# A change to a kernel

A Trainium2 kernel in raw Bass. Each change is traced through the code before it is run; then its result is given, and at the end why.

## The inputs

The reference program's inputs, by name, type and shape:

~~~text
L0_attn_x: float32 [2, 1024, 128]
L0_attn_w_qkv: float32 [128, 3072]
L0_attn_w_out: float32 [1024, 128]
L0_attn_b_out: float32 [128]
L0_attn_logit_scale: float32 [16, 1, 1]
L0_ffn_Wr: float32 [128, 8]
L0_ffn_W1: float32 [8, 128, 512]
L0_ffn_b1: float32 [8, 512]
L0_ffn_W2: float32 [8, 512, 128]
L0_ffn_b2: float32 [8, 128]
L0_c: float32 [2, 128]
L0_wmod: float32 [128, 768]
L1_attn_w_qkv: float32 [128, 3072]
L1_attn_w_o: float32 [1024, 128]
L1_attn_log_p: float32 [16, 1, 1]
L1_attn_log_a: float32 [16, 1, 1]
L1_attn_w1: float32 [32, 32]
L1_attn_b1: float32 [32]
L1_attn_w2: float32 [32, 16]
L1_attn_b2: float32 [16]
L1_ffn_router_weight: float32 [32, 128]
L1_ffn_e_score_correction_bias: float32 [32]
L1_ffn_gate_up_proj: float32 [32, 128, 128]
L1_ffn_down_proj: float32 [32, 128, 64]
L1_ffn_shared_gate: float32 [256, 128]
L1_ffn_shared_up: float32 [256, 128]
L1_ffn_shared_down: float32 [128, 256]
L1_c: float32 [2, 128]
L1_wmod: float32 [128, 768]
~~~

## The kernel

This version passes the check below. Parts that the changes do not touch are left out, as marked.

~~~python
from contextlib import ExitStack
import concourse.bass as bass
import numpy as np
from concourse import mybir
F32 = mybir.dt.float32
F16 = mybir.dt.float16
ALU = mybir.AluOpType
ACT = mybir.ActivationFunctionType
AX = mybir.AxisListType
P = 128
B = 2
N = 1024
D = 128
H = 16
DH = 64
NT = N // P
TT = B * NT
T = B * N
NP = H // 2
INNER = H * DH
BANK = 512
EXP_ROOM = 70.0
NEG = -1.0e30
E0, F0, CAP0 = 8, 512, int(T * 1.25 / 8)
E1, I1, SI, CAP1, TOP1 = 32, 64, 256, 256, 8
class Core:
    def __init__(self, nc, ctx, ins):
        self.nc, self.ctx, self.ins, self.named, self.count = nc, ctx, ins, {}, 0
    def sbuf(self, c, name, shape, dtype=F32):
        self.count += 1
        return c.enter_context(self.nc.sbuf_tensor(f"{name}_{self.count}", shape, dtype))
    def psum(self, c, name, width, dtype=F32):
        self.count += 1
        return c.enter_context(self.nc.psum_tensor(f"{name}_{self.count}", [P, width], dtype))
    def signals(self, names):
        out = []
        for n in names.split():
            if n not in self.named:
                self.named[n] = self.ctx.enter_context(self.nc.semaphore(n))
            out.append(self.named[n])
        return out
# ... lines 42 to 134 left out
def layer_norm(core, X, xT, ident, expo, shift, scale, bias_row=None, loads=None):
# ... lines 136 to 198 left out
def project_qkv(core, layer, b, xT, w_qkv, qT, kT, V, ident, extra, q_dram=None,
# ... lines 200 to 206 left out
    with ExitStack() as c:
# ... lines 208 to 212 left out
        U = [core.psum(c, "qkv_u", INNER) for _ in range(2)]
        Vp = core.psum(c, "qkv_v", INNER)
        Z = core.psum(c, "qkv_z", INNER)
        made, squared, ready = (q_made, k_made), (squared_q, squared_k), (q_ready, k_ready)
        T_made, T_out, dst = (qT_made, kT_made), (qT_out, kT_out), (qT, kT)
# ... lines 218 to 238 left out
        def _(pe):
            def project(t, j):
                pe.wait_ge(ready[j], t + 1)
                for h in range(2):
                    at = j * INNER + h * BANK
                    last = nc.tensor.matmul(U[j][:, h * BANK:(h + 1) * BANK], xs[:, :], w_qkv[:, at:at + BANK],
                                            start=True, stop=True)
                last.then_inc(made[j], 1)
            def project_v(t):
                pe.wait_ge(v_out, 2 * t + 2)
                for h in range(2):
                    at = 2 * INNER + h * BANK
# ... lines 251 to 253 left out
            def transpose(t, j):
                if j == 0:
                    pe.wait_ge(kT_out, 2 * t + 2)
                else:
                    pe.wait_ge(qT_out, 2 * t + 2)
                pe.wait_ge(ready[j], t + 2)
                for a in range(NP):
                    last = nc.tensor.transpose(Z[:, a * P:(a + 1) * P], qk[j][:, a * P:(a + 1) * P], ident[:, :])
                last.then_inc(T_made[j], 1)
# ... lines 263 to 268 left out
            with pe.Fori(1, NT) as t:
                pe.wait_ge(x_copied, t + 1)
                project(t, 0)
                transpose(t - 1, 0)
                project_v(t)
                project(t, 1)
# ... lines 275 to 278 left out
        def _(act):
            def square(t, j):
                act.wait_ge(made[j], t + 1)
                act.wait_ge(ready[j], t + 1)
                nc.scalar.activation(sq[j][:, :], U[j][:, :], ACT.Square).then_inc(squared[j], 1)
            def root(t, j):
                act.wait_ge(inverted, 2 * t + j + 1)
                nc.scalar.activation(rn[j][:, :], rn[j][:, :], ACT.Sqrt).then_inc(rooted, 1)
            def move_v(t):
                act.wait_ge(v_made, t + 1)
                for j in range(2):
                    nc.scalar.activation(V[:, bass.ds(t, 1), j * (H // 2):(j + 1) * (H // 2), :],
                                         Vp[:, j * BANK:(j + 1) * BANK].rearrange("p (a h d) -> p a h d", a=1, d=DH),
# ... lines 292 to 302 stand in the diff
                if follows:
                    move_T(t - 1, 0)
                if layer == 0:
                    root(t, 0)
                move_v(t)
                if layer == 0:
# ... lines 309 to 311 left out
                if layer == 0:
# ... lines 313 to 321 left out
        def _(dve):
            def normalize(t, j, first):
                n = 2 * t + j
                dve.wait_ge(squared[j], t + 1)
                nc.vector.tensor_reduce(rn[j][:, :], heads(sq[j]), axis=AX.X, op=ALU.add).then_inc(dve_step, 1)
                dve.wait_ge(dve_step, 5 * t + 3 * j + 1)
                nc.vector.tensor_scalar(rn[j][:, :], rn[j][:, :], 1e-24, None, op0=ALU.max).then_inc(dve_step, 1)
                dve.wait_ge(dve_step, 5 * t + 3 * j + 2)
                if j == 0:
                    nc.vector.reciprocal(rn[j][:, :], rn[j][:, :]).then_inc(dve_step, 1)
                    dve.wait_ge(dve_step, 5 * t + 3)
                    nc.vector.tensor_tensor(rn[j][:, :], rn[j][:, :], extra[:, :], op=ALU.mult).then_inc(inverted, 1)
                else:
                    nc.vector.reciprocal(rn[j][:, :], rn[j][:, :]).then_inc(inverted, 1)
                dve.wait_ge(rooted, n + 1)
                if not first:
                    dve.wait_ge(T_made[j], t)
                nc.vector.tensor_tensor(heads(qk[j]), heads(U[j]), rn[j][:, :].unsqueeze(2).to_broadcast([P, H, DH]),
                                        op=ALU.mult).then_inc(ready[j], 1)
            def rotate(t, j, first):
# ... lines 342 to 346 left out
                half = DH // 2
# ... lines 348 to 378 left out
    (s_made, exp_made, acc_step, sum_made, inv_made, pv_made, oT_out, y_made, y_scaled, x_done) = core.signals(
        "s_made exp_made acc_step sum_made inv_made pv_made oT_out y_made y_scaled x_done")
    core.clear_signals()
    RING, KB = 5, N // P
    groups = [(half, a) for half in range(N // BANK) for a in range(NP)]
# ... lines 384 to 389 left out
        oT = core.sbuf(c, "ca_oT", [P, NP, N])
        yg = core.sbuf(c, "ca_yg", [P, 4, D])
        S = [core.psum(c, "ca_s", 2 * BANK) for _ in range(2)]
        O = [core.psum(c, "ca_o", BANK) for _ in range(2)]
# ... lines 394 to 401 left out
            def scores(n):
                g, kb = steps[n]
                half, a = groups[g]
                if n >= 2:
                    pe.wait_ge(exp_made, n - 1)
                for s in range(2):
                    r = slice(DH * s, DH * s + DH)
                    last = nc.tensor.matmul(S[n % 2][:, s * BANK:(s + 1) * BANK], kT[r, a, kb * P:(kb + 1) * P],
                                            qT[r, a, half * BANK:(half + 1) * BANK], start=True, stop=True)
                last.then_inc(s_made, 1)
            def values(n):
                g, kb = steps[n]
                half, a = groups[g]
                pe.wait_ge(exp_made, n + 1)
                if kb == 0 and g >= 2:
                    pe.wait_ge(oT_out, g - 1)
                for s in range(2):
                    last = nc.tensor.matmul(O[g % 2][DH * s:DH * s + DH, :], V[:, kb, 2 * a + s, :],
                                            probs[n % RING][:, s * BANK:(s + 1) * BANK], start=(kb == 0), stop=(kb == KB - 1))
                last.then_inc(pv_made, 1)
# ... lines 422 to 429 left out
            def project(half):
                pe.wait_ge(oT_out, NP * (half + 1))
                if half:
                    pe.wait_ge(y_scaled, half)
                for t in range(4):
                    for a in range(NP):
                        at = half * BANK + t * P
                        last = nc.tensor.matmul(Y[:, t * D:(t + 1) * D], oT[:, a, at:at + P], w_out[:, a, :],
                                                start=(a == 0), stop=(a == NP - 1))
                last.then_inc(y_made, 1)
# ... lines 440 to 477 left out
            def normalize(g):
                half, a = groups[g]
                dve.wait_ge(inv_made, 2 * g + 2)
                dve.wait_ge(pv_made, KB * g + KB)
                nc.vector.tensor_tensor(oT[:, a, half * BANK:(half + 1) * BANK], O[g % 2][:, :], inv[:, :], op=ALU.mult).then_inc(oT_out, 1)
            def residual(half):
                dve.wait_ge(y_made, half + 1)
                if half:
                    dve.wait_ge(x_done, half)
                nc.vector.tensor_tensor(yg[:, :, :], Y[:, :].rearrange("p (t d) -> p t d", d=D),
                                        gate[:, b, :].unsqueeze(1).to_broadcast([P, 4, D]), op=ALU.mult).then_inc(y_scaled, 1)
                dve.wait_ge(y_scaled, half + 1)
                rows = X[:, b * NT + 4 * half:b * NT + 4 * half + 4, :]
                nc.vector.tensor_tensor(rows, rows, yg[:, :, :], op=ALU.add).then_inc(x_done, 1)
# ... lines 492 to 603 left out
def experts_first(core, X, xT, wts_dram, ident, gate_fm, loads):
    nc, ins = core.nc, core.ins
    FC, RING = F0 // P, 4
    (base_in, w_in0, w_in1, base_made, h_made, g_made, gw_made, down_made, y_out, yT_made, x_done) = core.signals(
        "base_in w_in0 w_in1 base_made h_made g_made gw_made down_made y_out yT_made x_done")
    core.clear_signals()
    w_in = (w_in0, w_in1)
    NJ = T // BANK
    U = NJ * FC
# ... lines 613 to 644 left out
            def hidden(s, k, n):
                j, f = divmod(k, FC)
                pe.wait_ge(g_made, n + k + 1)
                nc.tensor.matmul(Hp[k % RING][:, :], W1[s][:, f * P:(f + 1) * P], xT[:, j * BANK:(j + 1) * BANK],
                                 start=True, stop=True).then_inc(h_made, 1)
# ... lines 650 to 702 left out
        rows = X[:, 4 * j:4 * j + 4, :]
        nc.vector.tensor_tensor(rows, rows, back[j][:, :].rearrange("p (t d) -> p t d", d=D), op=ALU.add).then_inc(x_done, 1)
def prepare_second(core, ident, raw, raw_in, guT, dnT, rwT, sgT, suT, sdT):
# ... lines 706 to 708 left out
    NPAIR = E1 // 2
    with ExitStack() as c:
        gu, dn, rw, sg, su, sd = raw
        Z = [core.psum(c, "z", BANK) for _ in range(4)]
        block = c.enter_context(nc.Block())
        batches = []
# ... lines 715 to 753 left out
        bias = core.sbuf(c, "bias", [P, E1])
# ... lines 755 to 838 left out
def experts_second(core, X, xT, wts_dram, ident, gate_fm, guT, dnT, sgT, suT, sdT):
# ... lines 840 to 844 left out
    NJ, NPAIR, LIMIT, R = T // BANK, E1 // 2, 7.0, 2
    with ExitStack() as c:
# ... lines 847 to 853 left out
        units = [(m, j) for m in range(-2, NPAIR) for j in range(NJ)]
# ... lines 855 to 863 left out
        def _(pe):
# ... lines 865 to 873 left out
            def down(n):
# ... lines 875 to 877 left out
                nc.tensor.matmul(Y[j][:, :], wd, h[n % R][:, :], start=(m == -2), stop=(m == NPAIR - 1),
                                 skip_group_check=True).then_inc(down_made, 1)
# ... lines 880 to 884 left out
            for j in range(NJ):
                pe.wait_ge(y_out, j + 1)
                for t in range(4):
                    at = j * BANK + t * P
# ... lines 889 to 891 left out
        def _(dve):
# ... lines 893 to 918 left out
            dve.wait_ge(down_made, len(units))
            add_transposed(nc, dve, X, Y, yT, Gp + Up, gate_fm, y_out, yT_made, x_done)
        @block.scalar
        def _(act):
            for n in range(len(units)):
                act.wait_ge(g_cut, n + 1)
                if n >= R:
                    act.wait_ge(prod_made, n - R + 1)
# ... lines 927 to 933 stand in the diff
TILES = [i for m in range(NT // 2) for i in (NT // 2 - 1 - m, NT // 2 + m)]
ROW = N + P
def load_kerple(core, sp, loaded, par, b1, b2, w1k, kron1, kron2, hid_tab, score_tab):
    nc, ins = core.nc, core.ins
    w1, w2 = ins["L1_attn_w1"], ins["L1_attn_w2"]
    with nc.allow_non_contiguous_dma(reason="a few small weights"):
        for q in range(QQ):
            cols = slice(HID * q, HID * (q + 1))
            for a in range(QA):
                lo = 64 * a + H * q
                sp.dma_start(kron1[a][lo:lo + H, cols], w1[0:H, :]).then_inc(loaded, 16)
            sp.dma_start(w1k[H * q:H * (q + 1), cols], w1[H:2 * H, :]).then_inc(loaded, 16)
            sp.dma_start(kron2[cols, H * q:H * (q + 1)], w2).then_inc(loaded, 16)
            sp.dma_start(b1[cols, :], ins["L1_attn_b1"].rearrange("(m a) -> m a", a=1)).then_inc(loaded, 16)
        for r in range(P // H):
            rows = slice(H * r, H * (r + 1))
            sp.dma_start(par[rows, 0:1], ins["L1_attn_log_p"].rearrange("h a c -> h (a c)")).then_inc(loaded, 16)
            sp.dma_start(par[rows, 1:2], ins["L1_attn_log_a"].rearrange("h a c -> h (a c)")).then_inc(loaded, 16)
            sp.dma_start(b2[rows, 0:1], ins["L1_attn_b2"].rearrange("(h a) -> h a", a=1)).then_inc(loaded, 16)
    sp.dma_start(hid_tab[:, :], ins["const_dist"]).then_inc(loaded, 16)
    sp.dma_start(score_tab[:, :], ins["const_mask"]).then_inc(loaded, 16)
def kerple_tables(core, loaded, par, b1, b2, w1k, kron1, kron2, hid_tab, score_tab):
    nc = core.nc
    act_step, dve_step, tab_made, multiplied, done = core.signals("act_step dve_step tab_made multiplied done")
    core.clear_signals()
    with ExitStack() as c:
# ... lines 960 to 965 left out
        def _(dve):
# ... lines 967 to 976 left out
            nc.vector.scalar_tensor_tensor(score_tab[:, :], dist[:, :], b2[:, 0:1], sign[:, :], op0=ALU.add, op1=ALU.add).then_inc(done, 1)
            dve.wait_ge(multiplied, 1)
            dve.wait_ge(done, 1)
            nc.vector.tensor_scalar(hid_tab[:, :], ps[:, 0:TABLE], b1[:, 0:1], None, op0=ALU.add).then_inc(done, 1)
        @block.scalar
        def _(act):
            act.wait_ge(dve_step, 1)
            nc.scalar.activation(ex[:, :], ab[:, :], ACT.Exp, scale=-1.0).then_inc(act_step, 1)
            act.wait_ge(act_step, 1)
            nc.scalar.activation(ex[:, :], ex[:, :], ACT.Ln, bias=1.0).then_inc(act_step, 1)
            act.wait_ge(dve_step, 2)
            nc.scalar.activation(dist[:, :], dist[:, :], ACT.Ln, scale=par[:, 1:2], bias=1.0).then_inc(act_step, 1)
        @block.tensor
        def _(pe):
            pe.wait_ge(tab_made, 1)
            for at in range(0, TABLE, BANK):
# ... lines 993 to 1018 stand in the diff
        esum = core.sbuf(c, "esum", [P, NG])
        yg = core.sbuf(c, "yg", [P, D])
        PS = core.psum(c, "ps", 8 * BANK)
        bank = lambda n: PS[:, n * BANK:(n + 1) * BANK]
        block = c.enter_context(nc.Block())
        rows = arena[:, :].rearrange("p (g j) -> p g j", g=NG)
# ... lines 1025 to 1214 stand in the diff
                dve.wait_ge(h_made, n + 1)
# ... lines 1216 to 1250 stand in the diff
                    dve.wait_ge(x_done, k)
                nc.vector.tensor_tensor(yg[:, :], y[:, 0:D], gate[:, b, :], op=ALU.mult).then_inc(x_step, 1)
# ... lines 1253 to 1292 stand in the diff
    return {
        "const_dist": np.abs(behind).astype(np.float32),
        "const_mask": np.where(behind < 0, NEG, 0.0).astype(np.float32),
        "const_cos": tiles(np.cos(angle)),
        "const_sin": tiles(np.sin(angle)),
        "const_reset_e": reset_e,
        "const_ident": np.eye(P, dtype=np.float32),
        "const_tri": np.triu(np.ones((P, P), np.float32)),
        "const_reset": reset,
        "const_rev": np.arange(E0, 0, -1, dtype=np.float32)[None],
    }
def program(nc, ins, out, stages="01234"):
    with ExitStack() as ctx:
        core = Core(nc, ctx, ins)
        sb = lambda n, s: core.sbuf(ctx, n, s)
        kerple_in, weights_in, raw_in, q_stored = (ctx.enter_context(nc.semaphore(n))
                                                   for n in ("kerple_in", "weights_in", "raw_in", "q_stored"))
        X = sb("X", [P, TT, D])
        xT = sb("xT", [P, T])
        ident = sb("ident", [P, P])
        expo = sb("expo", [P, 1])
        mod = sb("mod", [P, 2, 6, B])
        gate = sb("gate", [P, 2, B, D])
        rows = sb("rows", [P, B, D])
        tri, ones = sb("tri", [P, P]), sb("ones", [P, P])
        q_dram = nc.dram_tensor("queries", (P, NP, N), F32, kind="Internal").ap()
        wts_dram = nc.dram_tensor("expert_weights", (E1, T), F32, kind="Internal").ap()
        modulation(core, X, ident, tri, ones, expo, mod, gate, rows)
        if "0" in stages:
            with ExitStack() as c:
                sc = lambda n, s: core.sbuf(c, n, s)
                w_qkv = sc("w_qkv", [P, 3 * INNER])
                w_out = sc("w_out", [P, NP, D])
                hscale = sc("hscale", [P, H])
                room = sc("exp_shift", [P, NP])
                def load_weights(sp):
                    sp.dma_start(w_qkv[:, :], ins["L0_attn_w_qkv"]).then_inc(weights_in, 16)
                    sp.dma_start(w_out[:, :, :], ins["L0_attn_w_out"].rearrange("(j p) d -> p j d", p=P)).then_inc(weights_in, 16)
                    sp.dma_start(hscale[:, :], ins["L0_attn_logit_scale"].rearrange("h a c -> (a c) h").to_broadcast([P, H])).then_inc(weights_in, 16)
                layer_norm(core, X, xT, ident, expo, mod[:, 0, 0, :], mod[:, 0, 1, :], rows, load_weights)
                qT, kT = (sc(n, [P, NP, N]) for n in ("qT", "kT"))
                V = sc("V", [P, NT, H, DH])
                clipped, scaled, room_step = core.signals("clipped scaled room_step")
                core.clear_signals()
                with nc.Block() as block:
                    @block.vector
                    def _(dve):
                        dve.wait_ge(weights_in, 48)
                        nc.vector.tensor_scalar(hscale[:, :], hscale[:, :], float(np.float32(np.log(1.0 / 0.01))), None, op0=ALU.min).then_inc(clipped, 1)
# ... lines 1342 to 1356 left out
        with ExitStack() as outer:
            sc = lambda n, s: core.sbuf(outer, n, s)
            kron1 = [sc("kron1", [P, P]) for _ in range(QA)]
            kron2, w1k = sc("kron2", [P, 64]), sc("w1k", [P, P])
            par, b2, b1 = sc("par", [P, 2]), sc("kb2", [P, 2]), sc("kb1", [P, 1])
            hid_tab, score_tab = sc("hid_tab", [P, TABLE]), sc("score_tab", [P, TABLE])
# ... lines 1363 to 1375 left out
            if "2" in stages:
# ... lines 1377 to 1381 left out
                with ExitStack() as c:
                    arena = core.sbuf(c, "arena", [P, NG * ROW])
                    kT = core.sbuf(c, "kT", [P, NP, N])
                    V = core.sbuf(c, "V", [P, NT, H, DH])
                    w_out = core.sbuf(c, "w_out", [P, NP, D])
                    qs = core.sbuf(c, "qs", [P, NP, P])
                    cos = core.sbuf(c, "cos", [P, NT, DH // 2])
                    sin = core.sbuf(c, "sin", [P, NT, DH // 2])
                    qT = arena[:, 0:NP * N].rearrange("p (a n) -> p a n", a=NP)
                    w_qkv = arena[:, NP * N:NP * N + 3 * INNER]
# ... lines 1392 to 1394 left out
                    def load_all_weights(sp):
                        load_weights(sp)
                        sp.dma_start(cos[:, :, :], ins["const_cos"]).then_inc(weights_in, 16)
                        sp.dma_start(sin[:, :, :], ins["const_sin"]).then_inc(weights_in, 16)
                        sp.dma_start(w_out[:, :, :], ins["L1_attn_w_o"].rearrange("(j p) d -> p j d", p=P)).then_inc(weights_in, 16)
                    layer_norm(core, X, xT, ident, expo, mod[:, 1, 0, :], mod[:, 1, 1, :], None, load_all_weights)
                    kerple_tables(core, *kerple)
                    for b in range(B):
# ... lines 1403 to 1409 stand in the diff
                dnT = core.sbuf(c, "dnT", [P, E1 // 2, D])
                rwT = core.sbuf(c, "rwT", [P, E1])
                sgT, suT = core.sbuf(c, "sgT", [P, SI]), core.sbuf(c, "suT", [P, SI])
                sdT = core.sbuf(c, "sdT", [P, 2, D])
                with ExitStack() as c2:
                    gu = core.sbuf(c2, "gu", [P, E1, D])
# ... lines 1416 to 1427 left out
                    layer_norm(core, X, xT, ident, expo, mod[:, 1, 3, :], mod[:, 1, 4, :], None, load_raw)
                    prepare_second(core, ident, (gu, dn, rw, sg, su, sd), raw_in, guT, dnT, rwT, sgT, suT, sdT)
# ... lines 1430 to 1433 left out
        with nc.Block() as block:
            @block.sync
            def _(sp):
                sp.dma_start(out.rearrange("b (t p) d -> p (b t) d", p=P), X[:, :, :]).then_inc(stored, 16)
# ... lines 1438 to 1448 left out
~~~

## The check

Each version is built for the chip and then run in the instruction-level simulator with its race detector on. The run must end, and the outputs must be finite and agree with the reference within bounds. A version can fail by a data race, a semaphore race, a deadlock, NaN or inf, wrong values, a read of memory that it has not written, or a refusal by the build. The simulator fills memory that was never written with NaN and refuses most reads of bytes that still belong to an earlier tile.

## Change 1, to the kernel above

~~~diff
--- before.py
+++ after.py
@@ -292,11 +292,15 @@
                                          ACT.Copy).then_inc(v_out, 1)
             def move_T(t, j):
                 act.wait_ge(T_made[j], t + 1)
-                z = Z[:, :].rearrange("p (a q) -> p a q", q=P)
-                half = z.shape[1] // 2
+                half = NP // 2
                 for s in range(2):
-                    nc.scalar.activation(dst[j][:, half * s:half * s + half, bass.ts(t, P)], z[:, half * s:half * s + half, :],
-                                         ACT.Copy).then_inc(T_out[j], 1)
+                    to, z = dst[j][:, half * s:half * s + half, bass.ts(t, P)], Z[:, s * BANK:(s + 1) * BANK]
+                    if layer == 1 and j == 0:
+                        to = to.rearrange("p a (r g) -> p a g r", g=NG)
+                        z = z.rearrange("p (a g r) -> p a g r", a=half, g=NG)
+                    else:
+                        z = z.rearrange("p (a q) -> p a q", a=half)
+                    nc.scalar.activation(to, z, ACT.Copy).then_inc(T_out[j], 1)
             def tile(t, follows):
                 if layer == 0:
                     square(t, 0)
@@ -927,7 +931,7 @@
                 nc.scalar.activation(a[n % R][:, :], g[n % R][:, :], ACT.Silu).then_inc(silu_made, 1)
 NG = 16
 QA, QQ = 2, 4
-ORIGIN = N - P + P // 2 + NG
+ORIGIN = N
 TABLE = ORIGIN + P
 HID = 2 * H
 QR = P // NG
@@ -993,26 +997,59 @@
                 w = min(BANK, TABLE - at)
                 last = nc.tensor.matmul(ps[:, at:at + w], w1k[0:64, :], dist[0:64, at:at + w], start=True, stop=True)
             last.then_inc(multiplied, 1)
-def refined_attention(core, b, X, arena, kT, V, w_out, ident, gate, qs, q_stored, q_dram, kron1, kron2, hid_tab, score_tab):
+def refined_attention(core, b, X, arena, kT, V, w_out, ident, gate, qs, q_stored, q_dram, kron1, kron2, hid_tab, score_tab, spare):
     nc = core.nc
-    SLOTS = 6
-    LAG = 4
-    f_in = core.signals("f_in0 f_in1 f_in2 f_in3 f_in4 f_in5")
-    (q_in, s_made, s_out_act, s_out_dve, h_made, hid_made, gelu_made, r_made, kerple_added, f_made, max_step,
+    SLOTS, LAG = 5, 3
+    f_in = core.signals("f_in0 f_in1")
+    (q_in, s_made, s_out_act, s_out_dve, h_made, hid_made, gelu_made, r_made, padded, kerple_added, f_made, max_step,
      max_made, p_made, inverted, p_normed, z_made, z_out, pv_made, oT_out, y_made, x_step, x_done) = core.signals(
-        "q_in s_made s_out_act s_out_dve h_made hid_made gelu_made r_made kerple_added f_made max_step "
+        "q_in s_made s_out_act s_out_dve h_made hid_made gelu_made r_made padded kerple_added f_made max_step "
         "max_made p_made inverted p_normed z_made z_out pv_made oT_out y_made x_step x_done")
     core.clear_signals()
     length = [(i + 1) * P for i in TILES]
     base = [0 if k % 2 == 0 else ROW - length[k] for k in range(NT)]
-    units = [(k, g, at, min(BANK, length[k] - at)) for k in range(NT) for g in range(NG) for at in range(0, length[k], BANK)]
-    first_unit = [next(n for n, u in enumerate(units) if u[0] == k) for k in range(NT)] + [len(units)]
-    per_batch = [NG // 4 if length[k] > BANK else NG // 2 if length[k] > BANK - P else NG for k in range(NT)]
-    batch_units = [per_batch[k] * -(-length[k] // BANK) for k in range(NT)]
-    z_lag = [batch_units[k] + LAG + 2 for k in range(NT)]
-    last_batch = [first_unit[k + 1] - batch_units[k] for k in range(NT)]
+    width = lambda k, g: TILES[k] * P + QR * (g + 1)
+    def cuts(k, g):
+        if length[k] <= BANK:
+            return [(0, width(k, g))]
+        half = length[k] // 2
+        return [(0, half), (half, width(k, g) - half)]
+    units = [(k, g, at, w) for k in range(NT) for g in range(NG) for at, w in cuts(k, g)]
+    U = len(units)
+    first_unit = [next(n for n, u in enumerate(units) if u[0] == k) for k in range(NT)] + [U]
+    per_group = [(first_unit[k + 1] - first_unit[k]) // NG for k in range(NT)]
+    sizes = [(5, 5, 4, 2) if length[k] > BANK else (7, 6, 3) if length[k] > 2 * P else (10, 6) if length[k] > P else (NG,)
+             for k in range(NT)]
+    batches = [(k, sum(sizes[k][:j]), sum(sizes[k][:j + 1]), first_unit[k] + per_group[k] * sum(sizes[k][:j + 1]) - 1)
+               for k in range(NT) for j in range(len(sizes[k]))]
+    ends = {last: (k, lo, hi) for k, lo, hi, last in batches}
+    turns = []
+    for k, lo, hi, last in batches:
+        pieces = [(k, g, c) for g in range(lo, hi) for c in range(0, length[k] // P, 4)]
+        rate = 2 if hi == NG else 1
+        turns += [(last + LAG + 3 + j // rate, *x) for j, x in enumerate(pieces)]
+    for j in range(1, len(turns)):
+        turns[j] = (max(turns[j][0], turns[j - 1][0]), *turns[j][1:])
+    turns_before = [sum(x[1] < k for x in turns) for k in range(NT + 1)]
+    turned = [max(x[0] for x in turns if x[1] == k) for k in range(NT)]
+    value_blocks = [(turned[k] + 1 + jb // 3, k, jb) for k in range(NT) for jb in range(length[k] // P)]
+    o_at = [max(x[0] for x in value_blocks if x[1] == k) for k in range(NT)]
+    y_at = [o_at[k] + 1 for k in range(NT)]
+    score_pieces = [(k, at, a) for k in range(NT) for at in range(0, length[k], BANK) for a in (0, 4, 2, 6, 1, 5, 3, 7)]
+    piece0 = [sum(x[0] < k for x in score_pieces) for k in range(NT + 1)]
+    def score_slot(p):
+        k = score_pieces[p][0]
+        if k == 0:
+            return -1
+        begin = y_at[k - 2] if k > 1 else 2
+        end = max(begin + 1, first_unit[k] - 2)
+        return min(first_unit[k] - 1, begin + (p - piece0[k]) * (end - begin) // (piece0[k + 1] - piece0[k]))
+    slots = [score_slot(p) for p in range(len(score_pieces))]
+    END = max(y_at) + 2
     with ExitStack() as c:
         work = core.sbuf(c, "work", [P, SLOTS, N])
+        own = core.sbuf(c, "stage", [P, 2 * BANK])
+        stage = (own, spare)
         oT = core.sbuf(c, "oT", [P, NP, P])
         mx = core.sbuf(c, "mx", [P, 2, NG])
         nmax = core.sbuf(c, "nmax", [P, NG])
@@ -1025,190 +1062,180 @@
         def F(n):
             k, g, at, w = units[n]
             return rows[:, g, base[k] + at:base[k] + at + w]
-        row = lambda k, g: rows[:, g, base[k]:base[k] + length[k]]
+        row = lambda k, g: rows[:, g, base[k]:base[k] + width(k, g)]
         hs = lambda n: work[:, n % SLOTS, :]
         hp = lambda n, a: bank(2 * (n % 2) + a)
-        rp = lambda n: bank(4 + n % 2)
-        O = lambda half: bank(4 + half)
-        zp = lambda n: bank(6 + n % 2)
-        y = bank(6)
-        def batch_done(k, n):
-            m = n - first_unit[k] + 1
-            if m <= 0 or m % batch_units[k]:
-                return []
-            q = m // batch_units[k]
-            return list(range((q - 1) * per_batch[k], q * per_batch[k]))
-        def rows_wait(eng, n):
-            if n >= SLOTS:
-                eng.wait_ge(f_in[n % SLOTS], 16 * (n // SLOTS))
+        rp, zp, sp_even, sp_odd = bank(4), bank(5), bank(6), bank(7)
+        O = lambda half: bank(6 + half)
+        y = zp
+        keys = lambda p: min(BANK, length[score_pieces[p][0]] - score_pieces[p][1])
+        at_unit = lambda n: [p for p in range(len(score_pieces)) if slots[p] == n]
         @block.sync
         def _(sp):
             sp.wait_ge(q_stored, 16 * NT * (b + 1))
-            for k in range(NT):
-                i = TILES[k]
-                if k:
-                    sp.wait_ge(s_made, H * k)
+            for p, (k, at, a) in enumerate(score_pieces):
+                if p == piece0[k] and k:
+                    i = TILES[k]
+                    sp.wait_ge(s_made, piece0[k])
                     sp.dma_start(qs[:, :, :], q_dram[:, :, i * P:(i + 1) * P]).then_inc(q_in, 16)
-                if k >= 2:
+                if p == piece0[k] and k >= 2:
                     sp.wait_ge(pv_made, k - 1)
-                for h in range(H):
-                    n = H * k + h
-                    if h % 2 == 0:
-                        sp.wait_ge(s_out_act, n // 2 + 1)
-                    else:
-                        sp.wait_ge(s_out_dve, n // 2 + 1)
-                    sp.dma_start(rows[h:h + P - H + 1:H, :, base[k]:base[k] + length[k]],
-                                 work[:, n % SLOTS, 0:length[k]]).then_inc(f_in[n % SLOTS], 16)
+                for odd, s_out in ((0, s_out_act), (1, s_out_dve)):
+                    h = 2 * (a ^ 2) + 1 if odd else 2 * a
+                    sp.wait_ge(s_out, p + 1)
+                    sp.dma_start(rows[h:h + P - H + 1:H, :, base[k] + at:base[k] + at + keys(p)],
+                                 stage[p % 2][:, odd * BANK:odd * BANK + keys(p)]).then_inc(f_in[p % 2], 16)
         @block.tensor
         def _(pe):
-            def scores(k):
-                if k:
+            def scores(p):
+                k, at, a = score_pieces[p]
+                if p:
+                    pe.wait_ge(s_out_act, p)
+                    pe.wait_ge(s_out_dve, p)
+                if p == piece0[k] and k:
                     pe.wait_ge(q_in, 16 * k)
-                    pe.wait_ge(hid_made, 2 * first_unit[k])
-                for h in range(H):
-                    n = H * k + h
-                    if h >= 2:
-                        if h % 2 == 0:
-                            pe.wait_ge(s_out_act, n // 2)
-                        else:
-                            pe.wait_ge(s_out_dve, n // 2)
-                    r = slice(DH * (h % 2), DH * (h % 2) + DH)
-                    for at in range(0, length[k], BANK):
-                        w = min(BANK, length[k] - at)
-                        last = nc.tensor.matmul(bank(2 * (h % 2) + at // BANK)[:, 0:w], qs[r, h // 2, :],
-                                                kT[r, h // 2, at:at + w], start=True, stop=True)
-                    last.then_inc(s_made, 1)
+                if p == piece0[k] and k >= 2:
+                    pe.wait_ge(oT_out, 2 * (k - 1))
+                w = keys(p)
+                nc.tensor.matmul(sp_even[:, 0:w], qs[0:DH, a, :], kT[0:DH, a, at:at + w], start=True, stop=True)
+                nc.tensor.matmul(sp_odd[:, 0:w], qs[DH:P, a ^ 2, :], kT[DH:P, a ^ 2, at:at + w],
+                                 start=True, stop=True).then_inc(s_made, 1)
             def hidden(n):
-                w = units[n][3]
+                k, g, at, w = units[n]
                 if n >= 2:
                     pe.wait_ge(hid_made, 2 * (n - 1))
+                if n == first_unit[k]:
+                    for s in range(2):
+                        pe.wait_ge(f_in[s], 32 * ((piece0[k + 1] + 1 - s) // 2))
                 for a in range(QA):
-                    last = nc.tensor.matmul(hp(n, a)[:, 0:w], kron1[a][:, :], F(n), start=True, stop=True)
+                    half = slice(64 * a, 64 * a + 64)
+                    last = nc.tensor.matmul(hp(n, a)[:, 0:w], kron1[a][half, :], F(n)[half, :], start=True, stop=True)
                 last.then_inc(h_made, 1)
             def refine(n):
                 w = units[n][3]
                 pe.wait_ge(gelu_made, n + 1)
-                if n >= 2:
-                    pe.wait_ge(f_made, n - 1)
+                if n:
+                    pe.wait_ge(f_made, n)
                 for a in range(QA):
-                    last = nc.tensor.matmul(rp(n)[64 * a:64 * a + 64, 0:w], kron2[:, 0:64], hs(n)[:, a * BANK:a * BANK + w],
+                    last = nc.tensor.matmul(rp[64 * a:64 * a + 64, 0:w], kron2[:, 0:64], hs(n)[:, a * BANK:a * BANK + w],
                                             start=True, stop=True)
                 last.then_inc(r_made, 1)
-            def transpose(n):
-                k, g, at, w = units[n]
+            def transpose(t):
+                _, k, g, c0 = turns[t]
                 pe.wait_ge(p_normed, NG * k + g + 1)
-                if n >= 2:
-                    pe.wait_ge(z_out, n - 1)
-                for c in range(0, w, P):
-                    last = nc.tensor.transpose(zp(n)[:, c:c + P], F(n)[:, c:c + P], ident[:, :])
+                pe.wait_ge(padded, (NG - 1) * k + min(g + 1, NG - 1))
+                if t:
+                    pe.wait_ge(z_out, t)
+                projected = sum(y_at[m] < turns[t][0] for m in range(NT))
+                if projected:
+                    pe.wait_ge(x_step, projected)
+                for c in range(c0, min(c0 + 4, length[k] // P)):
+                    at = base[k] + c * P
+                    last = nc.tensor.transpose(zp[:, (c - c0) * P:(c - c0 + 1) * P], rows[:, g, at:at + P], ident[:, :])
                 last.then_inc(z_made, 1)
-            def values(k):
-                pe.wait_ge(z_out, first_unit[k + 1])
-                pe.wait_ge(f_made, first_unit[k + 1])
+            def values(k, jb):
+                if jb == 0:
+                    pe.wait_ge(z_out, turns_before[k + 1])
+                    pe.wait_ge(s_out_act, piece0[min(k + 2, NT)])
+                    pe.wait_ge(s_out_dve, piece0[min(k + 2, NT)])
+                    if k:
+                        pe.wait_ge(oT_out, 2 * k)
                 blocks = length[k] // P
-                for jb in range(blocks):
-                    at = base[k] + jb * P
-                    for h in range(H):
-                        j = h // 2
-                        last = nc.tensor.matmul(O(j // 4)[DH * (h % 2):DH * (h % 2) + DH, (j % 4) * P:(j % 4 + 1) * P],
-                                                V[:, jb, h, :], rows[:, :, at + QR * h:at + QR * (h + 1)],
-                                                start=(jb == 0 and j % 4 == 0), stop=(jb == blocks - 1), skip_group_check=True)
-                last.then_inc(pv_made, 1)
+                at = base[k] + jb * P
+                for h in range(H):
+                    j = h // 2
+                    last = nc.tensor.matmul(O(j // 4)[DH * (h % 2):DH * (h % 2) + DH, (j % 4) * P:(j % 4 + 1) * P],
+                                            V[:, jb, h, :], rows[:, :, at + QR * h:at + QR * (h + 1)],
+                                            start=(jb == 0 and j % 4 == 0), stop=(jb == blocks - 1), skip_group_check=True)
+                if jb == blocks - 1:
+                    last.then_inc(pv_made, 1)
             def project(k):
                 pe.wait_ge(oT_out, 2 * k + 2)
+                pe.wait_ge(z_out, sum(x[0] <= y_at[k] for x in turns))
+                if k:
+                    pe.wait_ge(x_step, k)
                 for j in range(NP):
                     last = nc.tensor.matmul(y[:, 0:D], oT[:, j, :], w_out[:, j, :], start=(j == 0), stop=(j == NP - 1))
                 last.then_inc(y_made, 1)
-            scores(0)
-            for k in range(NT):
-                lo, hi = first_unit[k], first_unit[k + 1]
-                for s in range(SLOTS):
-                    pe.wait_ge(f_in[s], 16 * ((H * (k + 1) - s + SLOTS - 1) // SLOTS))
-                for n in range(lo, hi + LAG):
-                    if n < hi:
-                        hidden(n)
-                    if k and n == lo + 1:
-                        project(k - 1)
-                    if k and n == lo + LAG:
-                        pe.wait_ge(oT_out, 2 * k)
-                        pe.wait_ge(x_step, k)
-                    if n >= lo + LAG:
-                        refine(n - LAG)
-                    if lo <= n - z_lag[k] < last_batch[k]:
-                        transpose(n - z_lag[k])
-                for n in range(max(lo, hi + LAG - z_lag[k]), last_batch[k]):
-                    transpose(n)
-                if k + 1 < NT:
-                    scores(k + 1)
-                for n in range(last_batch[k], hi):
-                    transpose(n)
-                values(k)
-            project(NT - 1)
+            for n in range(-1, END):
+                if 0 <= n < U:
+                    hidden(n)
+                mine = at_unit(n)
+                for p in mine[:1]:
+                    scores(p)
+                if 0 <= n - LAG < U:
+                    refine(n - LAG)
+                for slot, k, jb in value_blocks:
+                    if slot == n:
+                        values(k, jb)
+                for t in range(len(turns)):
+                    if turns[t][0] == n:
+                        transpose(t)
+                for p in mine[1:]:
+                    scores(p)
+                if n in y_at:
+                    project(y_at.index(n))
         @block.scalar
         def _(act):
-            def score_out(n):
-                L = length[n // H]
-                act.wait_ge(s_made, n + 1)
-                if n >= H:
-                    act.wait_ge(r_made, first_unit[n // H])
-                rows_wait(act, n)
-                nc.scalar.activation(work[:, n % SLOTS, 0:L], PS[:, 0:L], ACT.Copy, scale=DH ** -0.5).then_inc(s_out_act, 1)
+            def score_out(p):
+                act.wait_ge(s_made, p + 1)
+                if p >= 2:
+                    act.wait_ge(f_in[p % 2], 32 * (p // 2))
+                nc.scalar.activation(stage[p % 2][:, 0:keys(p)], sp_even[:, 0:keys(p)], ACT.Copy, scale=DH ** -0.5).then_inc(s_out_act, 1)
             def gelu(n):
                 w = units[n][3]
                 act.wait_ge(hid_made, 2 * n + 2)
                 h2 = hs(n).rearrange("p (a w) -> p a w", a=QA)[:, :, 0:w]
                 nc.scalar.activation(h2, h2, ACT.Gelu).then_inc(gelu_made, 1)
-            def exponentials(k, groups):
-                for g in groups:
-                    act.wait_ge(max_made, NG * k + g + 1)
-                    nc.scalar.activation(row(k, g), row(k, g), ACT.Exp, bias=nmax[:, g:g + 1],
-                                         accum_out=esum[:, g:g + 1]).then_inc(p_made, 1)
-            def transposed_out(n):
-                w = units[n][3]
-                act.wait_ge(z_made, n + 1)
-                nc.scalar.activation(F(n).rearrange("p (c h r) -> p c h r", h=H, r=QR),
-                                     zp(n)[:, 0:w].rearrange("p (c r h) -> p c h r", h=H, r=QR), ACT.Copy).then_inc(z_out, 1)
-            for h in range(0, H, 2):
-                score_out(h)
-            for k in range(NT):
-                lo, hi = first_unit[k], first_unit[k + 1]
-                for n in range(lo, hi + LAG):
-                    if n < hi:
-                        gelu(n)
-                        exponentials(k, batch_done(k, n - LAG))
-                    if lo <= n - z_lag[k] < last_batch[k]:
-                        transposed_out(n - z_lag[k])
-                for n in range(max(lo, hi + LAG - z_lag[k]), last_batch[k]):
-                    transposed_out(n)
-                groups = batch_done(k, hi - 1)
-                each = -(-len(groups) // NP)
-                for j in range(NP):
-                    exponentials(k, groups[j * each:(j + 1) * each])
-                    if k + 1 < NT:
-                        score_out(H * (k + 1) + 2 * j)
-                for n in range(last_batch[k], hi):
-                    transposed_out(n)
+            def exponential(k, g):
+                act.wait_ge(max_made, NG * k + g + 1)
+                nc.scalar.activation(row(k, g), row(k, g), ACT.Exp, bias=nmax[:, g:g + 1],
+                                     accum_out=esum[:, g:g + 1]).then_inc(p_made, 1)
+            def transposed_out(t):
+                _, k, g, c0 = turns[t]
+                blocks = min(4, length[k] // P - c0)
+                act.wait_ge(z_made, t + 1)
+                at = base[k] + c0 * P
+                nc.scalar.activation(rows[:, g, at:at + blocks * P].rearrange("p (c h r) -> p c h r", h=H, r=QR),
+                                     zp[:, 0:blocks * P].rearrange("p (c r h) -> p c h r", h=H, r=QR), ACT.Copy).then_inc(z_out, 1)
+            def heads_out(k):
                 act.wait_ge(pv_made, k + 1)
                 if k:
                     act.wait_ge(y_made, k)
-                nc.scalar.activation(oT[:, 0:4, :].rearrange("p j (r g) -> p j r g", g=NG),
-                                     O(0).rearrange("p (j g r) -> p j r g", g=NG, r=QR), ACT.Copy).then_inc(oT_out, 1)
+                nc.scalar.activation(oT[:, 0:4, :].rearrange("p j q -> p (j q)"), O(0), ACT.Copy).then_inc(oT_out, 1)
+            for n in range(-1, END):
+                if 0 <= n < U:
+                    gelu(n)
+                mine = at_unit(n)
+                for p in mine[:1]:
+                    score_out(p)
+                for t in range(len(turns)):
+                    if turns[t][0] == n:
+                        transposed_out(t)
+                for p in mine[1:]:
+                    score_out(p)
+                if n - LAG - 1 in ends:
+                    k, lo, hi = ends[n - LAG - 1]
+                    for g in range(lo, hi):
+                        exponential(k, g)
+                if n in o_at:
+                    heads_out(o_at.index(n))
         @block.gpsimd
         def _(pool):
             for n, (k, g, at, w) in enumerate(units):
                 pool.wait_ge(h_made, n + 1)
-                start = ORIGIN - (TILES[k] * P + g) + at
+                if at + w == width(k, g) and width(k, g) < length[k]:
+                    nc.gpsimd.memset(rows[:, g, base[k] + width(k, g):base[k] + length[k]], 0.0).then_inc(padded, 1)
+                start = ORIGIN - (TILES[k] * P + QR * g) + at
                 nc.gpsimd.tensor_tensor(F(n), F(n), score_tab[:, start:start + w], op=ALU.add).then_inc(kerple_added, 1)
         @block.vector
         def _(dve):
             max_steps = 0
-            def score_out(n):
-                L = length[n // H]
-                dve.wait_ge(s_made, n + 1)
-                if n >= H:
-                    dve.wait_ge(r_made, first_unit[n // H])
-                rows_wait(dve, n)
-                nc.vector.tensor_scalar(work[:, n % SLOTS, 0:L], PS[:, 2 * BANK:2 * BANK + L], DH ** -0.5, None,
+            def score_out(p):
+                dve.wait_ge(s_made, p + 1)
+                if p >= 2:
+                    dve.wait_ge(f_in[p % 2], 32 * (p // 2))
+                nc.vector.tensor_scalar(stage[p % 2][:, BANK:BANK + keys(p)], sp_odd[:, 0:keys(p)], DH ** -0.5, None,
                                         op0=ALU.mult).then_inc(s_out_dve, 1)
             def hidden(n):
                 k, g, at, w = units[n]
@@ -1216,35 +1243,37 @@
                 if n >= SLOTS:
                     dve.wait_ge(r_made, n - SLOTS + 1)
                 for a in range(QA):
-                    start = ORIGIN - (TILES[k] * P + g + 64 * a) + at
+                    start = ORIGIN - (TILES[k] * P + QR * g + QR // QA * a) + at
                     nc.vector.tensor_tensor(hs(n)[:, a * BANK:a * BANK + w], hp(n, a)[:, 0:w], hid_tab[:, start:start + w],
                                             op=ALU.add).then_inc(hid_made, 1)
             def refined(n):
                 k, g, at, w = units[n]
                 dve.wait_ge(r_made, n + 1)
                 dve.wait_ge(kerple_added, n + 1)
-                nc.vector.tensor_tensor_reduce(out=F(n), in0=rp(n)[:, 0:w], in1=F(n), scale=1.0, scalar=2 * NEG,
+                nc.vector.tensor_tensor_reduce(out=F(n), in0=rp[:, 0:w], in1=F(n), scale=1.0, scalar=2 * NEG,
                                                op0=ALU.add, op1=ALU.max,
-                                               accum_out=mx[:, at // BANK, g:g + 1]).then_inc(f_made, 1)
-            def maxima(k, n):
+                                               accum_out=mx[:, int(at > 0), g:g + 1]).then_inc(f_made, 1)
+            def maxima(n):
                 nonlocal max_steps
-                groups = batch_done(k, n)
-                if not groups:
-                    return
-                gs = slice(groups[0], groups[-1] + 1)
+                k, lo, hi = ends[n]
+                gs = slice(lo, hi)
                 dve.wait_ge(f_made, n + 1)
-                if length[k] > BANK:
+                if per_group[k] > 1:
                     nc.vector.tensor_tensor(mx[:, 0, gs], mx[:, 0, gs], mx[:, 1, gs], op=ALU.max).then_inc(max_step, 1)
                     max_steps += 1
                     dve.wait_ge(max_step, max_steps)
-                nc.vector.tensor_scalar(nmax[:, gs], mx[:, 0, gs], -1.0, None, op0=ALU.mult).then_inc(max_made, len(groups))
-            def normalize(k, groups):
-                for g in groups:
-                    n = NG * k + g
-                    dve.wait_ge(p_made, n + 1)
-                    nc.vector.reciprocal(esum[:, g:g + 1], esum[:, g:g + 1]).then_inc(inverted, 1)
-                    dve.wait_ge(inverted, n + 1)
-                    nc.vector.tensor_scalar(row(k, g), row(k, g), esum[:, g:g + 1], None, op0=ALU.mult).then_inc(p_normed, 1)
+                nc.vector.tensor_scalar(nmax[:, gs], mx[:, 0, gs], -1.0, None, op0=ALU.mult).then_inc(max_made, hi - lo)
+            def normalize(k, g):
+                n = NG * k + g
+                dve.wait_ge(p_made, n + 1)
+                nc.vector.reciprocal(esum[:, g:g + 1], esum[:, g:g + 1]).then_inc(inverted, 1)
+                dve.wait_ge(inverted, n + 1)
+                nc.vector.tensor_scalar(row(k, g), row(k, g), esum[:, g:g + 1], None, op0=ALU.mult).then_inc(p_normed, 1)
+            def heads_out(k):
+                dve.wait_ge(pv_made, k + 1)
+                if k:
+                    dve.wait_ge(y_made, k)
+                nc.vector.tensor_copy(oT[:, 4:8, :].rearrange("p j q -> p (j q)"), O(1)).then_inc(oT_out, 1)
             def residual(k):
                 dve.wait_ge(y_made, k + 1)
                 if k:
@@ -1253,40 +1282,31 @@
                 dve.wait_ge(x_step, k + 1)
                 x = X[:, TILES[k] + b * NT, :]
                 nc.vector.tensor_tensor(x, x, yg[:, :], op=ALU.add).then_inc(x_done, 1)
-            for h in range(1, H, 2):
-                score_out(h)
-            for k in range(NT):
-                lo, hi = first_unit[k], first_unit[k + 1]
-                for n in range(lo, hi + LAG):
-                    if n < hi:
-                        hidden(n)
-                    if k and n == lo + 2:
-                        residual(k - 1)
-                    if n >= lo + LAG:
-                        refined(n - LAG)
-                        maxima(k, n - LAG)
-                    done = batch_done(k, n - LAG - 2)
-                    normalize(k, done[:len(done) // 2])
-                    done = batch_done(k, n - LAG - 3)
-                    normalize(k, done[len(done) // 2:])
-                groups = batch_done(k, hi - 1)
-                each = -(-len(groups) // NP)
-                for j in range(NP):
-                    if k + 1 < NT:
-                        score_out(H * (k + 1) + 2 * j + 1)
-                    normalize(k, groups[j * each:(j + 1) * each])
-                dve.wait_ge(pv_made, k + 1)
-                if k:
-                    dve.wait_ge(y_made, k)
-                nc.vector.tensor_copy(oT[:, 4:8, :].rearrange("p j (r g) -> p j r g", g=NG),
-                                      O(1).rearrange("p (j g r) -> p j r g", g=NG, r=QR)).then_inc(oT_out, 1)
-            residual(NT - 1)
+            for n in range(-1, END):
+                if 0 <= n < U:
+                    hidden(n)
+                if 0 <= n - LAG < U:
+                    refined(n - LAG)
+                    if n - LAG in ends:
+                        maxima(n - LAG)
+                for p in at_unit(n):
+                    score_out(p)
+                for back in (2, 3):
+                    if n - LAG - back in ends:
+                        k, lo, hi = ends[n - LAG - back]
+                        middle = hi if hi == NG else (lo + hi + 1) // 2
+                        for g in range(lo, middle) if back == 2 else range(middle, hi):
+                            normalize(k, g)
+                if n in o_at:
+                    heads_out(o_at.index(n))
+                if n - 1 in y_at:
+                    residual(y_at.index(n - 1))
 def host_constants():
     reset = np.ones((1, E1 * TT), np.float32)
     reset[:, ::TT] = 0.0
     reset_e = np.ones((1, E1 * TT), np.float32)
     reset_e[:, ::E1] = 0.0
-    behind = (np.arange(P) // H * NG).reshape(P, 1) + ORIGIN - np.arange(TABLE)[None]
+    behind = (np.arange(P) // H).reshape(P, 1) + ORIGIN - np.arange(TABLE)[None]
     freq = (np.float32(1.0) / np.float32(10000.0) ** (np.arange(0, DH, 2, dtype=np.float32) / np.float32(DH))).astype(np.float32)
     angle = np.outer(np.arange(N, dtype=np.float32), freq).astype(np.float32)
     tiles = lambda t: np.ascontiguousarray(t.reshape(NT, P, DH // 2).transpose(1, 0, 2).astype(np.float32))
@@ -1403,7 +1423,7 @@
                         project_qkv(core, 1, b, xT, w_qkv, qT, kT, V, ident, (cos, sin), q_dram,
                                     load=load_weights if b else None, weights=(weights_in, first + 64 + 16 * b),
                                     q_stored=q_stored, qs=qs)
-                        refined_attention(core, b, X, arena, kT, V, w_out, ident, gate[:, 1], qs, q_stored, q_dram, kron1, kron2, hid_tab, score_tab)
+                        refined_attention(core, b, X, arena, kT, V, w_out, ident, gate[:, 1], qs, q_stored, q_dram, kron1, kron2, hid_tab, score_tab, xT[:, 0:N])
         if "3" in stages:
             with ExitStack() as c:
                 guT = core.sbuf(c, "guT", [P, E1 // 2, 2, 2, I1])
~~~

### Trace

1. The diff, hunk by hunk.
- `move_T`: for layer 1, j=0, the output view becomes `p a g r`. It touches `Z`, `qT` and `T_out`.
- Constants: `ORIGIN` 976 to 1024, `TABLE` 1104 to 1152.
- `refined_attention` head: new argument `spare`, `SLOTS` 5, `LAG` 3, two `f_in` semaphores, `padded`, ragged `units`, and the schedule lists `turns`, `value_blocks`, `o_at`, `y_at`, `slots`. New tensor `stage` with two halves.
- Banks: hp 0-3, rp 4, zp and y 5, scores 6 and 7 shared with O.
- SP, PE, ACT and DVE each become one loop `for n in range(-1, END)`. Pool gains a `memset`.
- `behind` changes, and the call passes `xT[:, 0:N]`.

2. Query order. `to[p,a,g,r]` is column r*16+g and `z` is column 8g+r, so `qT` column r*16+g holds query 8g+r. The DMA `rows[h:h+P-H+1:H, ...]` puts it at partition h+16r, group g. The table gives p//16 + 1024 - start - j, with start = 1024 - (128i + 8g) + at. That is query minus key. For the hidden layer, 4a is `QR // QA * a`. O columns then come out as 8g+r, the natural order, so the plain copy in `heads_out` fits. The order closes.

3. Table bounds. The smallest start is 1024-(896+120+4) = 4. The largest end is 1032, below 1152. `units` widths never exceed 512.

4. K=64 hidden matmul. `kron1[a]` is loaded at rows `64 * a + H * q`, so the half `64*a:64*a+64` holds all the loaded weights. The two row tiles write different banks (2*(n%2)+a). Legal.

5. Space in bytes, from printed tensors.
- Top: 8192+8192+512+4+96+2048+1024+1024 = 21092.
- Outer: 1024+256+512+20+9216 = 11028.
- Stage: 73728+32768+32768+4096+4096+1024+1024 = 149504.
- Inner: work 20480, stage 4096, oT 4096, mx 128, nmax 64, esum 64, yg 512 = 29440.
- Total: 211064, against about 208 KiB, the usable size the Trainium skill's SBUF page states. `work` shrinks by what `stage` adds, so the real growth is 384 bytes. Lines left out could add tensors, but nothing printed overflows.

6. `spare` is batch 0's columns of `xT`. Does a later reader need them? Batch 0's `project_qkv` precedes the first attention. Batch 1 needs tokens 1024 and up, though its read is in lines left out. Stage 3 rewrites `xT` by `layer_norm`. No printed reader conflicts.

7. Staging. For p>=2, ACT and DVE wait `f_in[p % 2] >= 32 * (p // 2)`, which is both DMAs of every earlier p of that parity. SP issues the even DMA of p only after ACT has passed that wait, so no newer increment can stand in. `hidden` at `first_unit[k]` waits half of piece0[k+1] times 32: for k=0, 128 on each semaphore. Closed.

8. Timeline by hand. TILES = [3,4,2,5,1,6,0,7], lengths 512, 640, 384, 768, 256, 896, 128, 1024. first_unit = 0,16,48,64,96,112,144,160,192.
- k=0: batches end at 6,12,15. Turns: 12..18, 18..23, then 23. Values at 24 and 25, o_at 25, y_at 26.
- k=1: batches end at 25,35,43,47, with two pieces per group. Turns: 31..40, 41..50, 50..56, then 56. Values at 57 and 58, o_at 58, y_at 59.
- k=2: sizes (7,6,3), the first batch ends at 48+7-1 = 54. Turns start at 54+3+3 = 60.

9. Score slots. k=1 runs from 2 to 13. k=2 starts at 26. k=3 has begin = y_at[1] = 59 and end = max(60, 62) = 62, so slot = 59 + i*3//16: i=0..5 at 59, i=6..10 at 60, i=11..15 at 61. Five pieces, p=38..42, stand at slot 60.

10. Banks 6 and 7. values(1) waits `s_out_act` and `s_out_dve` for piece0[3]=32. scores(32) waits `oT_out` 4, after heads_out(1). The two uses alternate. Closed.

11. Bank 5: can the wait for y meet PE's own order? At n=60, `transpose(t)` for k=2, g=0 computes `projected = sum(y_at[m] < turns[t][0] ...)`. Values 26 and 59 are both below 60, so PE executes `pe.wait_ge(x_step, 2)`. The second `x_step` increment comes from residual(1). DVE runs it at n=60 through `if n - 1 in y_at`, at the end of its iteration.

12. DVE's order at n=60: hidden(60), refined(57), then `for p in at_unit(n): score_out(p)` over 38,39,40,41,42, then normalize, then residual(1). score_out(39) waits `s_made >= 40`. PE's order at n=60: hidden(60), scores(38) from `mine[:1]`, refine(57), the transpose, and only then `for p in mine[1:]: scores(p)`. So scores(39) sits behind the transpose.

13. Cycle: PE waits in transpose for x_step 2; that is behind DVE's score_out(39); that needs s_made 40; that is scores(39), behind PE's transpose. Could `x_step` reach 2 otherwise? The only increment is the `yg` product in residual, one per k, and residual(0) ran at n=27. ACT cannot help, since it increments neither semaphore. The queues do not overtake here: the Trainium skill's TensorE page allows only LDWEIGHTS to be pulled ahead, and Vector is strict FIFO.

14. Was the earlier projection harmless? y_at[0]=26, and n=27 has no turn (the next is 31), so residual(0) passes. Slot 59 has scores 32..37 but no turn.

15. Remaining places. Padding: 15 memsets per tile, matching `(NG - 1) * k + min(g + 1, NG - 1)`, each after `h_made`. rp: refine(n) waits `f_made` n. hs: DVE waits r_made n-4 with 5 slots. SP for k waits `pv_made` k-1 before overwriting rows of k-2. All close.

16. Weighing: no race or illegal operand is established before slot 60 in printed lines. The cycle at slot 60 follows from fixed program order and exact counts on every schedule. The forecast is that the second tile's projection and the third tile's first transpose leave PE and DVE waiting on each other for ever.

Verdict before the run: it deadlocks (chance of passing: 4 in 100).

### Result

The version deadlocked.

~~~text
DeadlockException: Deadlock detected!
simulate(): machine quiescent with 24 timeline(s) still parked — deadlock:
  core 0 I-10859: parked on SemWait { wait: SyncWait { sync_type: semaphore, id: 188, ant_name: Some("z_made"), wait_mode: sem_ge_imm, wait_value: Some(49), wait_reg: None }, receive_overhead_ns: 8 }
  core 0 I-11943: parked on SemWait { wait: SyncWait { sync_type: semaphore, id: 164, ant_name: Some("h_made"), wait_mode: sem_ge_imm, wait_value: Some(62), wait_reg: None }, receive_overhead_ns: 35 }
  core 0 I-12989: parked on SemWait { wait: SyncWait { sync_type: semaphore, id: 141, ant_name: Some("s_made"), wait_mode: sem_ge_imm, wait_value: Some(40), wait_reg: None }, receive_overhead_ns: 11 }
[cut]
~~~

## Trying a fix

Step 13 holds: z_made 49 is ACT at k=2's first turn, h_made 62 is Pool at unit 61, and s_made 40 is DVE in score_out(39). residual(1) must precede DVE's slot-60 score_out loop; then every PE wait stays. Slot 175 uses the same line.

~~~diff
--- before.py
+++ after.py
@@ -1290,4 +1290,6 @@
                     if n - LAG in ends:
                         maxima(n - LAG)
+                if n - 1 in y_at:
+                    residual(y_at.index(n - 1))
                 for p in at_unit(n):
                     score_out(p)
@@ -1300,6 +1302,4 @@
                 if n in o_at:
                     heads_out(o_at.index(n))
-                if n - 1 in y_at:
-                    residual(y_at.index(n - 1))
 def host_constants():
     reset = np.ones((1, E1 * TT), np.float32)
~~~

At slot 60, residual(1) needs only project(1), which PE issued at slot 59. Before it stand hidden(60) and refined(57), whose matmuls precede the blocked transpose. Of the later tiles, only slot 175 has a turn directly after a projection, and it has no scores. No count or space changes. A race or wrong value after slot 60 could still have been hidden, but the remaining bank and row handovers recount as closed. Chance of passing: 85 in 100.

The patched version failed with a data race.

~~~text
RaceCondition: Single-core race (core 0)
WRITE(mx_179) without proper synchronization with prior op READ(mx_179) which is DVE instruction #1772, but this WRITE is only synchronized with DVE instructions through #1771.
Prior Instruction I-14191 : DVE TensorScalarPtr out=[dt.float32@nmax_180_set:[[16, 128], [1, 16]]] in=[dt.float32@mx_179_set:[[32, 128], [1, 16]], -1] op0=AluOpType.mult reverse0=False op1=AluOpType.bypass reverse1=False apply_transpose=False is_tensor_scalar_addr=False is_scalar_tensor_tensor=False is_tensor_tensor_scan=False negate_second_output=False  update:S[max_made]+=16
[cut]
~~~

### A second try, on top of the first

The deadlock is gone; the run reaches a race it hid. In the message DVE's `nmax` product (#1772) reads 16 columns of `mx` and raises `max_made` by 16: tile 6 alone, whose batch is `(NG,)`. Its `maxima(159)` runs at slot 162. `refined(160)` writes `mx` column 0 at slot 163, while `normalize`, whose `p_made` wait would prove that read finished, starts at slot 164. So DVE is known finished only through #1771. The change's single batch and lagged `normalize` set this off; in other tiles column 0 belongs to an earlier batch, normalized before the next tile's first write. A repair must order each tile's first `mx` write after the previous tile's maxima: wait `max_made` at `NG * k` there, whatever the batch sizes.

~~~diff
--- before.py
+++ after.py
@@ -1251,4 +1251,6 @@
                 dve.wait_ge(r_made, n + 1)
                 dve.wait_ge(kerple_added, n + 1)
+                if k and n == first_unit[k]:
+                    dve.wait_ge(max_made, NG * k)
                 nc.vector.tensor_tensor_reduce(out=F(n), in0=rp[:, 0:w], in1=F(n), scale=1.0, scalar=2 * NEG,
                                                op0=ALU.add, op1=ALU.max,
~~~

Batches of a tile add exactly 16 to `max_made`, so before `refined(160)` the count is 112, all raised by DVE one slot earlier; the wait needs no other engine and cannot deadlock. Later increments follow it in DVE's own order. The `nmax` reuse comes after `p_made` waits, the `esum` reuse after ACT's `max_made` wait. What remains is the rest of tiles 6 and 7 and batch 1, not yet run, where bounds, waits and the turn at slot 175 recount as closed. Chance of passing: 84 in 100.

The patched version passed the check.

The run confirms both patches in the check, though not on a chip: the move cures the deadlock and the wait cures the race. `max_made` also orders tiles whose `mx` columns were already proven free, and at tile 7 DVE gives up issuing `refined(160)` before the last maxima end. "A repair must order each tile's first `mx` write" is too broad: only tile 7's first write lacked proof that the earlier read of its column had finished. The second try's "The change's single batch" is wrong: the removed `per_batch` also put all 16 groups of tile 6 into one batch. Its "all raised by DVE one slot earlier" holds only for tile 6's 16 of the 112 counts; DVE raised the other 96 earlier still, so the wait is safe from deadlock all the same. No other place shows.

## Why change 1 failed

The code's program order decides the first fault: a wait may not stand ahead of work that its own release needs. Before the change DVE ran `residual(k - 1)` at `lo + 2` of tile k, behind the `score_out` calls of tile k. PE issued the matmuls that those calls wait for, `scores(k)`, ahead of its own `pe.wait_ge(x_step, k)` at `lo + LAG`, so no cycle closed.

The race detector decides the second: a later write on DVE needs a wait or an explicit drain showing that DVE's earlier read of the same columns has finished. Before the change `normalize` ran for a tile's last batch, with its `p_made` waits, before the next tile's `refined`.

On a chip the deadlock would hang too (not run): the TensorE page lets only LDWEIGHTS be pulled ahead, and VectorE is strict FIFO.

The trace in hindsight. The forecast was right. Steps 11 to 13 decided it, on the counts of steps 8 and 9, which hold when recounted. The space sum of 211064 bytes also holds. One statement in step 1 is false: only PE, ACT and DVE loop over `range(-1, END)`, while SP loops over `enumerate(score_pieces)`. The forecast does not rest on it. Step 6 rested on left-out lines for batch 1's reads of `xT`; the patched version passed with `spare` as it was, so the check found no conflict there. Step 15 did not examine reuse of `mx`, `nmax` and `esum` across tiles. The first try's run found `mx` racing behind the deadlock, at the tile whose groups form one batch. The patched version passed with single copies of all three, `mx` ordered by a wait.

To carry over. When per-engine loops are driven by a shared computed schedule, list for one colliding iteration each engine's order of waits and increments, and check that no engine waits for an increment that another engine issues only after work queued behind that wait. Then check for each buffer reused across tiles that a wait or an explicit drain which proves the last read finished stands before the next write. Include the tile with the fewest batches, since a wait that protects the others may come too late there.
